# A change to a kernel

A Trainium2 kernel in raw Bass. Each change is traced through the code before it is run; then its result is given, and at the end why.

## The inputs

From the reference program:

~~~python
kernel_name = 'mk_seq_postln_d1_jaxref_r8_69b791'
~~~

The reference program's inputs, by name, type and shape:

~~~text
L0_attn_x: float32 [1, 1024, 256]
L0_attn_wq: float32 [256, 256]
L0_attn_wk: float32 [256, 64]
L0_attn_wv: float32 [256, 64]
L0_attn_wo: float32 [256, 256]
L0_ffn_router_weight: float32 [16, 256]
L0_ffn_router_bias: float32 [16]
L0_ffn_gate_up_proj: float32 [16, 256, 512]
L0_ffn_gate_up_proj_bias: float32 [16, 512]
L0_ffn_down_proj: float32 [16, 256, 256]
L0_ffn_down_proj_bias: float32 [16, 256]
~~~

## The kernel

This version passes the check below. Parts that the changes do not touch are left out, as marked.

~~~python
from contextlib import ExitStack
import numpy as np
import concourse.bass as bass
from concourse import mybir
ALU = mybir.AluOpType
ACT = mybir.ActivationFunctionType
AX = mybir.AxisListType
F32 = mybir.dt.float32
F32R = mybir.dt.float32r
BF16 = mybir.dt.bfloat16
I32 = mybir.dt.int32
U32 = mybir.dt.uint32
T, C = 1024, 256
HEADS, KV, DH = 32, 8, 8
WINDOW = 64
REP = HEADS // KV
P = 128
TILES = T // P
Q = 64
CC = C // P
FEAT = 32
GRP = 4
HALVES = KV // GRP
ROW_NEGMAX = 3 * DH
ROW_PAD = 3 * DH + 2
NEG = -1e30
E, D, TOPK = 16, 256, 4
# ... lines 28 to 32 left out
def wait_apart(eng, semaphore, value, settled, settled_value):
    eng.wait_ge(settled, settled_value)
    eng.wait_ge(semaphore, value)
def constants():
    inv = (1.0 / 10000.0 ** (np.arange(0, DH, 2, dtype=np.float32) / np.float32(DH))).astype(np.float32)
# ... lines 38 to 40 left out
    ident = np.eye(P, dtype=np.float32)
# ... lines 42 to 61 left out
def build(nc, a, out):
    with ExitStack() as ctx:
# ... lines 64 to 68 left out
        ident = sb("ident", [P, P])
# ... lines 70 to 82 left out
        logits = sb("logits", [P, TILES, E])
        router = sb("router", [P, CC, E])
        router_b = sb("router_b", [1, E])
        ones_row = sb("ones_row", [1, P])
# ... lines 87 to 109 left out
        q_t = [sb(f"q_t{p}", [P, 2, HALVES * REP, Q], F32R) for p in range(2)]
        q_max = [sb(f"q_max{p}", [P, 2, HALVES * REP, Q], F32R) for p in range(2)]
# ... lines 112 to 114 left out
        z_tile = [sb(f"z_tile{p}", [P, C]) for p in range(2)]
# ... lines 116 to 118 left out
        neg_max = sb("neg_max", [P, 8, GRP])
        max_rows = sb("max_rows", [P, 8, GRP, FEAT], F32R)
        probs = [sb(f"probs{i}", [P, 512]) for i in range(4)]
        o_tok = sb("o_tok", [P, 16, FEAT])
        o_inv = sb("o_inv", [P, 16])
        o_norm = sb("o_norm", [P, 16, DH])
        o_parts = sb("o_parts", [P, 16, FEAT], F32R)
        o_back = [sb(f"o_back{i}", [P, 16 * FEAT]) for i in range(2)]
        o_t = sb("o_t", [P, HALVES * REP, P], F32R)
# ... lines 128 to 134 left out
        zT_own = sb("zT_own", [P, CC, P])
        bank = [ctx.enter_context(nc.psum_tensor(f"bank{i}", [P, 512], F32)) for i in range(8)]
        b_mix, b_qt, b_o, b_s1, b_s2 = bank[0], bank[1:3], bank[3], bank[4:6], bank[6:8]
# ... lines 138 to 205 left out
        def ffn_tensor(pe):
# ... lines 207 to 235 left out
            def score_bias():
# ... lines 237 to 242 left out
                for b in (6, 7, 4, 5):
                    for tile in range(2):
                        t = 2 * ((b - 6) % 4) + tile
                        m = pe.matmul(bank[b][:, tile * C:(tile + 1) * C], scores_t[:, t * P:(t + 1) * P], down_b[:, :],
                                      start=True, stop=True)
                    m.then_inc(s["bias_done"], 1)
            def expert(e, i, k, first=False, last=False):
                unit(e, k, 0, 0)
                unit(e, k, 0, 1)
                if first:
# ... lines 253 to 258 left out
            pe.wait_ge(s["zT_lo_ready"], TILES)
            experts(pe, expert)
            down(E - 1, 1, 1)
        def ffn_scalar(act):
            def gelu(e, c, h, first):
                n = 4 * e + 2 * c + h
                act.wait_ge(s["gate_ready"], n + 1)
                if not (first and c == 0):
                    act.wait_ge(s["hid_ready"], n - 1)
                act.activation(glu[h][:, :], gate[h][:, :], ACT.Gelu_apprx_sigmoid).then_inc(s["glu_ready"], 1)
            def hi_of_hidden(e, c, h):
                n = 4 * e + 2 * c + h
                act.wait_ge(s["hid_ready"], n + 1)
                if not (isinstance(e, int) and e == 0):
                    act.wait_ge(s["y_done"], 4 * (e - 1) + 2 * c + 2)
                act.activation(hid_hi[c][:, h, :], hid[h][:, :], ACT.Copy).then_inc(s["hid_hi_ready"], 1)
            def split_up(e, i, k, early=False):
# ... lines 276 to 278 left out
                act.activation(w_up_hi[k][:, :, :], w_up[k][:, :, :], ACT.Copy).then_inc(s["w_up_hi_ready"], 1)
            def split_down(e, k, early=False):
                if not early:
                    act.wait_ge(s["y_done"], 4 * (e - 1))
                act.activation(w_dn_hi[k][:, :, :], w_dn[k][:, :, :], ACT.Copy).then_inc(s["w_dn_hi_ready"], 1)
            def expert(e, i, k, first=False, last=False):
                for c in range(2):
                    for h in range(2):
                        gelu(e, c, h, first)
                        hi_of_hidden(e, c, h)
                        if not last and (c, h) == (0, 0):
                            split_up(e + 1, i + k, 1 - k, first)
                        if not last and (c, h) == (0, 1):
                            split_down(e + 1, 1 - k, first)
# ... lines 293 to 297 left out
            for h in range(2):
                m = act.activation(scores_t[:, h * 512:(h + 1) * 512], bank[4 + h][0:E, :], ACT.Copy)
            m.then_inc(s["scores_t_ready"], 1)
            experts(act, expert)
        def ffn_vector(dve):
            def route_weights():
                dve.wait_ge(s["logits_ready"], TILES)
                for t in range(TILES):
                    dve.max(top_val[:, t, :], logits[:, t, :]).then_inc(s["top_done"], 1)
                dve.wait_ge(s["top_done"], TILES)
                for t in range(TILES):
                    dve.max_index(top_idx[:, t, :], top_val[:, t, :], logits[:, t, :]).then_inc(s["top_done"], 1)
                dve.tensor_tensor(top_rel[:, :, :], top_val[:, :, 0:TOPK],
                                  top_val[:, :, 0:1].broadcast_to([P, TILES, TOPK]), ALU.subtract).then_inc(s["top_rel_ready"], 1)
# ... lines 312 to 314 left out
                for r in range(TOPK):
                    m = dve.tensor_tensor(top_hot[:, :, r, :],
                                          expert_no.rearrange("p (o e) -> p o e", o=1).broadcast_to([P, TILES, E]),
                                          top_idx_f[:, :, r:r + 1].broadcast_to([P, TILES, E]), ALU.is_equal)
                m.then_inc(s["hot_ready"], 1)
                dve.wait_ge(s["top_exp_ready"], 1)
                dve.tensor_reduce(top_sum[:, :], top_exp[:, :, :], AX.X, ALU.add).then_inc(s["top_sum_ready"], 1)
# ... lines 322 to 324 left out
                dve.tensor_tensor(top_w[:, :, :], top_exp[:, :, :],
                                  top_inv[:, :].rearrange("p (t o) -> p t o", o=1).broadcast_to([P, TILES, TOPK]), ALU.mult
# ... lines 327 to 329 left out
                for r in range(TOPK):
                    m = dve.tensor_tensor(top_hot_w[:, :, r, :], top_hot[:, :, r, :],
                                          top_w[:, :, r:r + 1].broadcast_to([P, TILES, E]), ALU.mult)
                m.then_inc(s["hot_w_ready"], 1)
                dve.wait_ge(s["hot_w_ready"], 1)
                dve.tensor_reduce(scores_e[:, :, :], top_hot_w[:, :, :, :].rearrange("p t r e -> p t e r"), AX.X, ALU.add
                                  ).then_inc(s["scores_ready"], 1)
            def start_acc():
                dve.wait_ge(s["z_ready"], TILES)
                for i, b in enumerate((6, 7, 4, 5)):
                    dve.wait_ge(s["bias_done"], i + 1)
                    t = 2 * ((b - 6) % 4)
                    dve.tensor_tensor(acc[:, t:t + 2, :], bank[b][:, :].rearrange("p (t c) -> p t c", t=2), z_res[:, t:t + 2, :],
                                      ALU.add).then_inc(s["acc_ready"], 1)
                dve.wait_ge(s["acc_ready"], 4)
                dve.sem_inc(s["y_free"], 4)
            def gate_up(e, c, h, first):
                n = 4 * e + 2 * c + h
                dve.wait_ge(s["gu_done"], n + 1)
                if not (first and c == 0):
                    dve.wait_ge(s["glu_ready"], n - 1)
                dve.tensor_scalar(gate[h][:, :], bank[2 * h][:, :], up_b[:, bass.ds(e, 1), h:h + 1].rearrange("p o b -> p (o b)"),
                                  LIMIT, ALU.add, ALU.min).then_inc(s["gate_ready"], 1)
                dve.tensor_scalar(up[h][:, :], bank[2 * h + 1][:, :], up_b[:, bass.ds(e, 1), 2 + h:3 + h].rearrange("p o b -> p (o b)"),
                                  LIMIT, ALU.add, ALU.min).then_inc(s["gu_free"], 1)
                dve.wait_ge(s["gu_free"], n + 3)
                dve.tensor_scalar(up1[h][:, :], up[h][:, :], -LIMIT, 1.0, ALU.max, ALU.add).then_inc(s["up1_ready"], 1)
            def hidden(e, c, h, first=False):
# ... lines 358 to 360 left out
                if not (first and c == 0):
                    dve.wait_ge(s["hid_lo_ready"], n - 1)
                dve.tensor_tensor(hid[h][:, :], up1[h][:, :], glu[h][:, :], ALU.mult).then_inc(s["hid_ready"], 1)
            def accumulate(e, c):
                for pair in range(2):
# ... lines 366 to 368 left out
                    for tile in range(2):
                        t = 4 * c + 2 * pair + tile
                        i = dve.scalar_tensor_tensor(acc[:, t, :], bank[4 + 2 * c + pair][:, tile * C:(tile + 1) * C],
                                                     scores_e[:, t, bass.ds(e, 1)], acc[:, t, :], ALU.mult, ALU.add)
# ... lines 373 to 375 left out
            def expert(e, i, k, first=False, last=False):
                for c in range(2):
                    for h in range(2):
                        gate_up(e, c, h, first)
                        hidden(e, c, h, first)
                        if h == 0 and not first:
                            accumulate(e - 1, c)
                        if first and (c, h) == (0, 1):
# ... lines 384 to 391 left out
            def apply(c):
                dve.wait_ge(s["out_rstd_ready"], c + 1)
                for t in range(4 * c, 4 * c + 4):
                    dve.tensor_scalar(z_res[:, t, :], acc[:, t, :], out_mv[:, t, 0:1], out_rstd[:, t:t + 1],
                                      ALU.subtract, ALU.mult).then_inc(s["out_ready"], 1)
# ... lines 397 to 399 left out
            accumulate(E - 1, 0)
            finish(0)
            accumulate(E - 1, 1)
# ... lines 403 to 405 left out
        def ffn_gpsimd(pool):
            def lo_of_hidden(e, c, h):
                n = 4 * e + 2 * c + h
                pool.wait_ge(s["hid_hi_ready"], n + 1)
                pool.tensor_tensor(hid_lo[c][:, h, :], hid[h][:, :], hid_hi[c][:, h, :].bitcast(F32), ALU.subtract
                                   ).then_inc(s["hid_lo_ready"], 1)
            def split_up(e, k):
                pool.wait_ge(s["w_up_hi_ready"], e + 1)
                pool.tensor_tensor(w_up_lo[k][:, :, :], w_up[k][:, :, :], w_up_hi[k][:, :, :].bitcast(F32), ALU.subtract
                                   ).then_inc(s["w_up_ready"], 1)
            def split_down(e, k):
                pool.wait_ge(s["w_dn_hi_ready"], e + 1)
                pool.tensor_tensor(w_dn_lo[k][:, :, :], w_dn[k][:, :, :], w_dn_hi[k][:, :, :].bitcast(F32), ALU.subtract
                                   ).then_inc(s["w_ready"], 1)
            def expert(e, i, k, first=False, last=False):
# ... lines 421 to 427 left out
            def roots(c):
                t = slice(4 * c, 4 * c + 4)
                pool.wait_ge(s["out_mv_ready"], 4 * c + 4)
                pool.tensor_tensor(out_var[:, t], out_mv[:, t, 1], c_eps.broadcast_to([P, 4]), ALU.add
                                   ).then_inc(s["out_var_ready"], 1)
                pool.wait_ge(s["out_var_ready"], c + 1)
                pool.tensor_tensor(out_rstd[:, t], out_var[:, t], c_minus_half.broadcast_to([P, 4]), ALU.pow
                                   ).then_inc(s["out_rstd_ready"], 1)
            split_up(0, 0)
            split_down(0, 0)
            experts(pool, expert)
            roots(0)
            roots(1)
# ... lines 441 to 451 stand in the diff
                sp.dma_start(xT[p][:, :, :], a["x_t"].rearrange("(c p) (t n) -> p t c n", p=P, n=P)[:, t, :, :]
                             ).then_inc(s[f"xT_in{p}"], 16)
            load_tile(0, 0)
            sp.dma_start(w_qkv[:, :, :], a["w_qkv"].rearrange("(c p) n -> p c n", p=P)).then_inc(s["qkv_w_in"], 16)
# ... lines 456 to 459 left out
            sp.dma_start(ident[:, :], a["c_ident"]).then_inc(s["consts_in"], 16)
# ... lines 461 to 463 left out
            sp.dma_start(router[:, :, :], a["router_t"].rearrange("(c p) e -> p c e", p=P)).then_inc(s["router_in"], 16)
            sp.dma_start(router_b[:, :], a["router_b"]).then_inc(s["router_in"], 16)
            with sp.Fori(1, TILES // 2) as i:
# ... lines 467 to 470 left out
        @block.tensor
        def _(pe):
            def qkv(t, p):
                pe.wait_ge(s["xT_ready"], t + 1)
                n = 0
                for c in range(CC):
                    for x, w in ((xT_hi, w_qkv_hi), (xT_lo, w_qkv_hi), (xT_hi, w_qkv_lo)):
                        m = pe.matmul(b_mix[:, 0:QKV], x[p][:, c, :], w[:, c, :], start=n == 0, stop=n == 3 * CC - 1)
                        n += 1
                m.then_inc(s["qkv_done"], 1)
            def transpose_qk(t, p):
                pe.wait_ge(s["qk_lo_ready"], t + 1)
                pe.wait_ge(s["qk_dup_ready"], t + 1)
                for h in range(HALVES):
                    for j in range(REP):
                        f = (h * REP + j) * GRP
                        m = pe.transpose(b_qt[h][:, j * P:(j + 1) * P], qk_parts[p][:, f:f + GRP, :].bitcast(F32), ident[:, :])
                    m.then_inc(s["q_transposed"], 1)
                pe.wait_ge(s["v_psum_read"], t + 1)
                for h in range(HALVES):
                    f = HEADS + h * GRP
# ... lines 492 to 498 stand in the diff
                    pe.wait_ge(s["k_lead_ready"], t + 1)
                if not (early and n < 2):
                    pe.wait_ge(s["max_done"], 8 * t + n - 1)
                b = b_s1[n % 2]
                pe.matmul(b[:, :], ident_b[:, :], mask[:, 0, :], start=True, stop=False)
                j = h * REP + 2 * pp
# ... lines 505 to 522 stand in the diff
                pe.matmul(b[:, :], ident_b[:, :], mask[:, 1, :], start=True, stop=False)
                for g in range(2):
                    m = pe.matmul(b[:, g * 256:(g + 1) * 256], k_t[p][:, h * GRP + 2 * gp + g, qt * Q:qt * Q + P],
# ... lines 526 to 541 stand in the diff
                pe.wait_ge(s["o_t_ready"], 2 * t + 2)
                for j in range(HALVES * REP):
                    m = pe.matmul(b_mix[:, 0:C], o_t[:, j, :], w_o3[:, j, :], start=j == 0, stop=j == HALVES * REP - 1)
                m.then_inc(s["attn_done"], 1)
# ... lines 546 to 558 stand in the diff
                qkv(0, 0)
                pe.wait_ge(s["const_ready"], 1)
# ... lines 561 to 612 stand in the diff
        def _(act):
            def v_copies(t, p, early):
                act.wait_ge(s["rope_terms"], t + 1)
                if not early:
                    act.wait_ge(s["pv_done"], 8 * (t - 1))
                v = b_mix[:, C + KV * DH:QKV].rearrange("p (k d) -> p k d", d=DH)
                act.activation(v_own[p][:, :, 0:DH], v, ACT.Copy)
                act.activation(v_lead[p][Q:P, :, 0:DH], v[0:Q], ACT.Copy).then_inc(s["v_psum_read"], 1)
            def q_copies(t, p):
                for h in range(HALVES):
                    act.wait_ge(s["q_transposed"], 2 * t + h + 1)
                    act.activation(q_t[p][:, :, h * REP:(h + 1) * REP, :],
                                   b_qt[h][:, :].rearrange("p (j s q) -> p s j q", j=REP, s=2), ACT.Copy
                                   ).then_inc(s["q_t_ready"], 1)
            def exponentials(t, n, early):
                act.wait_ge(s["s2_done"], 8 * t + n + 1)
                if not (early and n < 4):
# ... lines 630 to 654 stand in the diff
                if not first:
                    act.wait_ge(s["v_psum_read"], t + 1)
                act.activation(v_lead[p][0:Q, :, 0:DH], (v_own[1 - p] if not first else v_zero)[Q:P, :, 0:DH], ACT.Copy
                               ).then_inc(s["v_ready"], 1)
            v_zero = v_own[1]
            def head():
# ... lines 661 to 704 stand in the diff
                    dve.wait_ge(s["k_transposed"], t - 1)
                parts = qk_parts[p]
                dve.tensor_copy(parts[:, :, 0:DH], roped[:, :, :]).then_inc(s["qk_hi_ready"], 1)
                dve.wait_ge(s["qk_hi_ready"], t + 1)
                dve.tensor_tensor(parts[:, 0:HEADS, 2 * DH:3 * DH], roped[:, 0:HEADS, :],
                                  parts[:, 0:HEADS, 0:DH].bitcast(F32), ALU.subtract)
                dve.tensor_tensor(parts[:, HEADS:QK_HEADS, DH:2 * DH], roped[:, HEADS:QK_HEADS, :],
                                  parts[:, HEADS:QK_HEADS, 0:DH].bitcast(F32), ALU.subtract).then_inc(s["qk_lo_ready"], 1)
            def k_copies(t, p, early):
                dve.wait_ge(s["k_transposed"], t + 1)
                if not early:
                    dve.wait_ge(s["s2_done"], 8 * (t - 1))
                    dve.wait_ge(s["k_lead_ready"], t)
                for h in range(HALVES):
                    m = dve.tensor_tensor(
                        k_t[p][:, h * GRP:(h + 1) * GRP, WINDOW:WINDOW + P],
                        b_mix[:, h * P:(h + 1) * P].rearrange("p (o n) -> p o n", o=1).broadcast_to([P, GRP, P]),
                        group_of.rearrange("p (g o) -> p g o", o=1).broadcast_to([P, GRP, P]), ALU.mult)
                m.then_inc(s["k_t_ready"], 1)
            def row_max(t, n):
# ... lines 725 to 770 stand in the diff
                if not first:
                    dve.wait_ge(s["z_ready"], t)
                dve.tensor_tensor(resid[:, :], b_mix[:, 0:C], x_res[:, bass.ds(t, 1), :].rearrange("p o c -> p (o c)"), ALU.add
                                  ).then_inc(s["resid_ready"], 1)
                dve.wait_ge(s["resid_ready"], t + 1)
                dve.bn_stats(stats[:, :], resid[:, :]).then_inc(s["stats_ready"], 1)
                wait_apart(dve, s["stats_ready"], t + 1, s["x_in"], 16)
                dve.bn_aggr(mean_var[:, :], stats[:, :]).then_inc(s["mean_var_ready"], 1)
            def setup():
# ... lines 780 to 782 left out
                dve.tensor_tensor(w_qkv_lo[:, :, :], w_qkv[:, :, :], w_qkv_hi[:, :, :].bitcast(F32), ALU.subtract
                                  ).then_inc(s["w_qkv_ready"], 1)
                dve.wait_ge(s["consts_in"], 80)
                dve.tensor_copy(ident_b[:, :], ident[:, :])
                dve.tensor_copy(mask[:, :, :], mask_f[:, :, :]).then_inc(s["const_ready"], 1)
                dve.wait_ge(s["presets"], 1)
            def setup_late():
                dve.wait_ge(s["o_w_in"], 16)
                dve.tensor_copy(w_o_hi[:, :, :], w_o[:, :, :]).then_inc(s["w_o_hi_ready"], 1)
                dve.wait_ge(s["w_o_hi_ready"], 1)
                dve.scalar_tensor_tensor(w_o3[:, :, :], w_o_hi[:, :, :].bitcast(F32), lo_row, w_o[:, :, :],
                                         ALU.mult, ALU.add).then_inc(s["w_o_ready"], 1)
# ... lines 795 to 825 stand in the diff
            def copy(to, from_, shape):
                return pool.tensor_tensor(to, from_, c_one.rearrange("p (a b) -> p a b", a=1).broadcast_to(shape), ALU.mult)
            def split_x(t, half_t, p, early):
                if not early:
                    pool.wait_ge(s["qkv_done"], t - 1)
                pool.wait_ge(s[f"xT_in{p}"], 16 * half_t + 16)
                copy(xT_hi[p][:, :, :], xT[p][:, :, :], [P, CC, P]).then_inc(s["xT_hi_ready"], 1)
                pool.wait_ge(s["xT_hi_ready"], t + 1)
                pool.tensor_tensor(xT_lo[p][:, :, :], xT[p][:, :, :], xT_hi[p][:, :, :].bitcast(F32), ALU.subtract
                                   ).then_inc(s["xT_ready"], 1)
            def duplicate_hi(t, p, early):
# ... lines 837 to 841 left out
                copy(parts[:, HEADS:QK_HEADS, 2 * DH:3 * DH], roped[:, HEADS:QK_HEADS, :], [P, KV, DH]
                     ).then_inc(s["qk_dup_ready"], 1)
            def carry_keys(t, p, early):
                if not early:
                    pool.wait_ge(s["s2_done"], 8 * (t - 1))
                pool.wait_ge(s["k_t_ready"], t)
                copy(k_t[p][:, :, 0:WINDOW], k_t[1 - p][:, :, P:P + WINDOW].bitcast(F32), [P, KV, WINDOW]
                     ).then_inc(s["k_lead_ready"], 1)
            def root(t):
                n = ROOT_STEPS * t
                def step(k, out_, x, y, op):
# ... lines 853 to 864 stand in the diff
                                   ALU.subtract).then_inc(s["zT_lo_ready"], 1)
            def head():
                pool.memset(ones_row[:, :], 1.0)
                for c, value in ((c_eps, EPS), (c_minus_half, -0.5), (c_minus_one, -1.0), (c_one, 1.0)):
                    pool.memset(c, value)
                for v in (*v_lead, *v_own):
                    pool.memset(v[:, :, :], 0.0)
                pool.memset(o_parts[:, :, :].bitcast(F32), 0.0)
# ... lines 873 to 878 stand in the diff
                pool.wait_ge(s["consts_in"], 80)
                for parts in qk_parts:
                    m = pool.tensor_copy(parts[:, :, 3 * DH:FEAT], qk_const[:, :, :])
                m.then_inc(s["qk_const_ready"], 1)
                pool.tensor_copy(k_t[0][:, :, 0:WINDOW],
# ... lines 884 to 899 stand in the diff
           "c_rope", "c_ident", "c_mask", "c_small", "c_qk")
def kernel(L0_attn_x, L0_attn_wq, L0_attn_wk, L0_attn_wv, L0_attn_wo, L0_ffn_router_weight, L0_ffn_router_bias,
           L0_ffn_gate_up_proj, L0_ffn_gate_up_proj_bias, L0_ffn_down_proj, L0_ffn_down_proj_bias):
# ... lines 903 to 905 left out
    wq = np.asarray(L0_attn_wq).reshape(C, HALVES, GRP, REP, DH).transpose(0, 1, 3, 2, 4).reshape(C, C)
    wo = np.asarray(L0_attn_wo).reshape(HALVES, GRP, REP, DH, C).transpose(0, 2, 1, 3, 4)
    wo3 = np.zeros((HALVES, REP, GRP, FEAT, C), wo.dtype)
    for r in range(3):
        wo3[:, :, :, r * DH:(r + 1) * DH] = wo
    gu = np.asarray(L0_ffn_gate_up_proj).reshape(E, C, D, 2).transpose(0, 1, 3, 2).reshape(E, C, 2 * D)
    gub = np.asarray(L0_ffn_gate_up_proj_bias).reshape(E, CC, P, 2).transpose(2, 0, 3, 1).reshape(P, E, 4)
    arrays = {
        "x": x, "x_t": x.T, "w_qkv": np.concatenate([wq, np.asarray(L0_attn_wk), np.asarray(L0_attn_wv)], 1),
        "w_o": wo3.reshape(HALVES * REP * P, C), "router_t": np.asarray(L0_ffn_router_weight).T,
        "router_b": np.asarray(L0_ffn_router_bias)[None, :], "w_up": gu, "w_dn": np.asarray(L0_ffn_down_proj),
# ... lines 917 to 921 left out
    out = nc.dram_tensor("out", (1, T, C), F32, kind="ExternalOutput").ap()
# ... lines 923 to 925 left out
~~~

## The check

Each version is built for the chip and then run in the instruction-level simulator with its race detector on. The run must end, and the outputs must be finite and agree with the reference within bounds. A version can fail by a data race, a semaphore race, a deadlock, NaN or inf, wrong values, a read of memory that it has not written, or a refusal by the build. The simulator fills memory that was never written with NaN and refuses most reads of bytes that still belong to an earlier tile.

## Change 1, to the kernel above

~~~diff
--- before.py
+++ after.py
@@ -441,11 +441,13 @@
         block = ctx.enter_context(nc.Block())
         def iterations(eng, head, iteration):
             head()
-            iteration(0, 0, 0, has_route=False)
-            with eng.Fori(0, TILES // 2 - 1) as i:
+            iteration(0, 0, 0, first=True, early=True)
+            iteration(1, 0, 1, early=True)
+            with eng.Fori(1, TILES // 2 - 1) as i:
+                iteration(2 * i, i, 0)
                 iteration(2 * i + 1, i, 1)
-                iteration(2 * i + 2, i + 1, 0)
-            iteration(TILES - 1, TILES // 2 - 1, 1, has_front=False)
+            iteration(TILES - 2, TILES // 2 - 1, 0, ahead=False)
+            iteration(TILES - 1, TILES // 2 - 1, 1, front=False, ahead=False)
         @block.sync
         def _(sp):
             def load_tile(t, p):
@@ -492,7 +494,7 @@
                     m = pe.transpose(b_mix[:, h * P:(h + 1) * P], qk_parts[p][:, f:f + GRP, :].bitcast(F32), ident[:, :])
                 m.then_inc(s["k_transposed"], 1)
             def scores_for_max(t, p, n, early):
-                qt, h, pp = n // 4, n // 2 % 2, n % 2
+                h, qt, pp = n // 4, n // 2 % 2, n % 2
                 if n == 0:
                     pe.wait_ge(s["q_t_ready"], 2 * t + 2)
                     pe.wait_ge(s["k_t_ready"], t + 1)
@@ -505,18 +507,16 @@
                 pe.matmul(b[:, :], q_t[p][:, qt, j:j + 2, :].rearrange("p j q -> p (j q)"),
                           k_t[p][:, h * GRP:(h + 1) * GRP, qt * Q:qt * Q + P], start=False, stop=True
                           ).then_inc(s["s1_done"], 1)
-            def transpose_max(t):
-                pe.wait_ge(s["max_rows_ready"], t + 1)
-                for h in range(HALVES):
-                    for qt in range(2):
-                        for pp in range(2):
-                            m = pe.transpose(b_qt[h][:, (2 * qt + pp) * P:(2 * qt + pp + 1) * P],
-                                             max_rows[:, qt * 4 + h * 2 + pp, :, :].bitcast(F32), ident[:, :])
-                    m.then_inc(s["max_transposed"], 1)
+            def transpose_max(t, h):
+                pe.wait_ge(s["max_rows_ready"], 2 * t + h + 1)
+                for block in range(4):
+                    m = pe.transpose(b_qt[h][:, block * P:(block + 1) * P], max_rows[:, 4 * h + block, :, :].bitcast(F32),
+                                     ident[:, :])
+                m.then_inc(s["max_transposed"], 1)
             def scores(t, p, n, early):
-                qt, h, gp = n // 4, n // 2 % 2, n % 2
-                if n == 0:
-                    pe.wait_ge(s["q_max_ready"], 2 * t + 2)
+                h, qt, gp = n // 4, n // 2 % 2, n % 2
+                if n % 4 == 0:
+                    pe.wait_ge(s["q_max_ready"], 2 * t + h + 1)
                 if not (early and n < 2):
                     pe.wait_ge(s["exp_done"], 8 * t + n - 1)
                 b = b_s2[n % 2]
@@ -526,16 +526,16 @@
                                   q_max[p][:, qt, h * REP:(h + 1) * REP, :], start=False, stop=g == 1)
                 m.then_inc(s["s2_done"], 1)
             def values(t, p, n, early):
-                qt, h, gp = n // 4, n // 2 % 2, n % 2
+                h, qt, gp = n // 4, n // 2 % 2, n % 2
                 if n == 0:
                     pe.wait_ge(s["v_ready"], t + 1)
                 if n % 4 == 0 and not (early and n == 0):
-                    pe.wait_ge(s["o_tok_ready"], 2 * t + qt)
+                    pe.wait_ge(s["o_tok_ready"], 2 * t + h)
                 pe.wait_ge(s["exp_done"], 8 * t + n + 1)
                 v = (v_lead, v_own)[qt][p]
                 for g in range(2):
                     r = (2 * gp + g) * FEAT
-                    m = pe.matmul(b_o[r:r + FEAT, h * 256:(h + 1) * 256], v[:, h * GRP + 2 * gp + g, :],
+                    m = pe.matmul(b_o[r:r + FEAT, qt * 256:(qt + 1) * 256], v[:, h * GRP + 2 * gp + g, :],
                                   probs[n % 4][:, g * 256:(g + 1) * 256], start=True, stop=True)
                 m.then_inc(s["pv_done"], 1)
             def out_proj(t):
@@ -546,13 +546,13 @@
             def transpose_z(t, p):
                 pe.wait_ge(s["z_ready"], t + 1)
                 for c in range(CC):
-                    m = pe.transpose(b_mix[:, c * P:(c + 1) * P], z_tile[p][:, c * P:(c + 1) * P], ident[:, :])
+                    m = pe.transpose(b_qt[1][:, c * P:(c + 1) * P], z_tile[p][:, c * P:(c + 1) * P], ident[:, :])
                 m.then_inc(s["z_transposed"], 1)
             def route(t):
                 pe.wait_ge(s["zT_hi_ready"], t + 1)
                 for c in range(CC):
-                    pe.matmul(b_mix[:, 0:E], zT_own[:, c, :], router[:, c, :], start=c == 0, stop=False)
-                pe.matmul(b_mix[:, 0:E], ones_row[:, :], router_b[:, :], start=False, stop=True
+                    pe.matmul(b_qt[1][:, 0:E], zT_own[:, c, :], router[:, c, :], start=c == 0, stop=False)
+                pe.matmul(b_qt[1][:, 0:E], ones_row[:, :], router_b[:, :], start=False, stop=True
                           ).then_inc(s["logits_done"], 1)
             def head():
                 pe.wait_ge(s["w_qkv_ready"], 1)
@@ -561,52 +561,63 @@
                 transpose_qk(0, 0)
                 for n in range(8):
                     scores_for_max(0, 0, n, True)
-                transpose_max(0)
+                    if n == 4:
+                        transpose_max(0, 0)
+                pe.wait_ge(s["k_t_ready"], 1)
+                qkv(1, 1)
+                transpose_max(0, 1)
                 pe.wait_ge(s["w_o_ready"], 1)
                 pe.wait_ge(s["router_in"], 32)
-            def iteration(t, half_t, p, has_route=True, has_front=True):
-                early = not has_route
-                if has_front:
-                    if has_route:
-                        pe.wait_ge(s["resid_ready"], t)
-                    else:
-                        pe.wait_ge(s["k_t_ready"], 1)
-                    qkv(t + 1, 1 - p)
-                scores(t, p, 0, early)
-                scores(t, p, 1, early)
+            def iteration(t, half_t, p, first=False, early=False, front=True, ahead=True):
+                scores(t, p, 0, first)
+                scores(t, p, 1, first)
                 for n in range(3):
-                    values(t, p, n, early)
-                    scores(t, p, n + 2, early)
-                if has_front:
+                    values(t, p, n, first)
+                    scores(t, p, n + 2, first)
+                if front:
                     transpose_qk(t + 1, 1 - p)
                 for n in range(3, 8):
-                    values(t, p, n, early)
+                    values(t, p, n, first)
                     if n + 2 < 8:
-                        scores(t, p, n + 2, early)
-                    if has_front:
-                        scores_for_max(t + 1, 1 - p, n - 3, False)
-                if has_route:
-                    if has_front:
-                        pe.wait_ge(s["k_t_ready"], t + 2)
-                    transpose_z(t - 1, 1 - p)
-                if has_front:
-                    for n in range(5, 8):
-                        scores_for_max(t + 1, 1 - p, n, False)
-                        if n == 5 and has_route:
-                            route(t - 1)
-                elif has_route:
-                    route(t - 1)
-                if has_route:
-                    pe.wait_ge(s["logits_ready"], t)
-                else:
-                    pe.wait_ge(s["k_t_ready"], 2)
-                out_proj(t)
-                if has_front:
-                    transpose_max(t + 1)
+                        scores(t, p, n + 2, first)
+                    if n == 6 and not first:
+                        if front:
+                            pe.wait_ge(s["k_t_ready"], t + 2)
+                        else:
+                            pe.wait_ge(s["resid_ready"], t - 1)
+                        out_proj(t - 1)
+                    if n > 3 and front:
+                        scores_for_max(t + 1, 1 - p, n - 4, False)
+                if not early:
+                    transpose_z(t - 2, p)
+                if front:
+                    scores_for_max(t + 1, 1 - p, 4, False)
+                    transpose_max(t + 1, 0)
+                    scores_for_max(t + 1, 1 - p, 5, False)
+                if not early:
+                    route(t - 2)
+                if ahead:
+                    if first:
+                        pe.wait_ge(s["k_t_ready"], 2)
+                    else:
+                        pe.wait_ge(s["resid_ready"], t)
+                    qkv(t + 2, p)
+                if front:
+                    scores_for_max(t + 1, 1 - p, 6, False)
+                    scores_for_max(t + 1, 1 - p, 7, False)
+                    if not early:
+                        pe.wait_ge(s["logits_ready"], t - 1)
+                    transpose_max(t + 1, 1)
             iterations(pe, head, iteration)
-            pe.wait_ge(s["resid_ready"], TILES)
+            pe.wait_ge(s["logits_ready"], TILES - 2)
+            transpose_z(TILES - 2, 0)
+            pe.wait_ge(s["resid_ready"], TILES - 1)
+            out_proj(TILES - 1)
+            route(TILES - 2)
+            pe.wait_ge(s["logits_ready"], TILES - 1)
             transpose_z(TILES - 1, 1)
             route(TILES - 1)
+            pe.wait_ge(s["resid_ready"], TILES)
             pe.wait_ge(s["logits_ready"], TILES)
             ffn_tensor(pe)
         @block.scalar
@@ -630,25 +641,26 @@
                     act.wait_ge(s["pv_done"], 8 * t + n - 3)
                 act.activation(probs[n % 4][:, :], b_s2[n % 2][:, :], ACT.Exp, scale=float(DH) ** -0.5
                                ).then_inc(s["exp_done"], 1)
-            def normalised(t, p, early):
+            def normalised(t, p):
                 act.wait_ge(s["rstd_step"], ROOT_STEPS * t + ROOT_STEPS)
                 act.activation(z_tile[p][:, :], resid[:, :], ACT.Identity, bias=shift[:, :], scale=rstd[:, :])
                 act.activation(z_res[:, bass.ds(t, 1), :].rearrange("p o c -> p (o c)"), resid[:, :], ACT.Identity,
                                bias=shift[:, :], scale=rstd[:, :]).then_inc(s["z_ready"], 1)
-            def o_copy(t, qt, early):
-                act.wait_ge(s["o_back_ready"], 2 * t + qt + 1)
-                if not early and qt == 0:
+            def o_copy(t, h, early):
+                act.wait_ge(s["o_back_ready"], 2 * t + h + 1)
+                if not early and h == 0:
                     act.wait_ge(s["attn_done"], t)
-                act.activation(o_t[:, :, qt * Q:(qt + 1) * Q], o_back[qt][:, :].rearrange("p (j q) -> p j q", q=Q), ACT.Copy
+                act.activation(o_t[:, h * REP:(h + 1) * REP, :].rearrange("p j (s q) -> p j s q", s=2),
+                               o_back[h][:, :].rearrange("p (s j q) -> p j s q", s=2, j=REP), ACT.Copy
                                ).then_inc(s["o_t_ready"], 1)
             def z_copies(t):
                 act.wait_ge(s["z_transposed"], t + 1)
-                zp = b_mix[:, 0:C].rearrange("p (c n) -> p c n", c=CC)
+                zp = b_qt[1][:, 0:C].rearrange("p (c n) -> p c n", c=CC)
                 act.activation(zT_own[:, :, :], zp, ACT.Copy).then_inc(s["zT_own_ready"], 1)
                 act.activation(zT_hi[:, :, bass.ts(t, P)], zp, ACT.Copy).then_inc(s["zT_hi_ready"], 1)
             def logits_copy(t):
                 act.wait_ge(s["logits_done"], t + 1)
-                act.activation(logits[:, bass.ds(t, 1), :], b_mix[:, 0:E].rearrange("p (o e) -> p o e", o=1), ACT.Copy
+                act.activation(logits[:, bass.ds(t, 1), :], b_qt[1][:, 0:E].rearrange("p (o e) -> p o e", o=1), ACT.Copy
                                ).then_inc(s["logits_ready"], 1)
             def front_v(t, p, first, early):
                 v_copies(t, p, early)
@@ -661,44 +673,50 @@
                 act.wait_ge(s["presets_v"], 1)
                 front_v(0, 0, True, True)
                 q_copies(0, 0)
-            def iteration(t, half_t, p, has_route=True, has_front=True):
-                early = not has_route
-                exponentials(t, 0, early)
-                exponentials(t, 1, early)
-                if has_front:
-                    front_v(t + 1, 1 - p, False, early)
+            def iteration(t, half_t, p, first=False, early=False, front=True, ahead=True):
+                exponentials(t, 0, first)
+                exponentials(t, 1, first)
+                if front:
+                    front_v(t + 1, 1 - p, False, first)
                 for n in range(2, 5):
-                    exponentials(t, n, early)
-                if has_front:
+                    exponentials(t, n, first)
+                if front:
                     q_copies(t + 1, 1 - p)
-                for n in range(5, 8):
-                    exponentials(t, n, early)
-                o_copy(t, 0, early)
-                o_copy(t, 1, early)
-                if has_route:
-                    z_copies(t - 1)
-                    logits_copy(t - 1)
-                normalised(t, p, early)
+                exponentials(t, 5, first)
+                exponentials(t, 6, first)
+                exponentials(t, 7, first)
+                o_copy(t, 0, first)
+                if not early:
+                    z_copies(t - 2)
+                if not first:
+                    normalised(t - 1, 1 - p)
+                if not early:
+                    logits_copy(t - 2)
+                o_copy(t, 1, first)
             iterations(act, head, iteration)
+            z_copies(TILES - 2)
+            logits_copy(TILES - 2)
+            normalised(TILES - 1, 1)
             z_copies(TILES - 1)
             logits_copy(TILES - 1)
             ffn_scalar(act)
         @block.vector
         def _(dve):
-            def rope_qk(t, p, early):
+            def rope_terms(t):
                 dve.wait_ge(s["qkv_done"], t + 1)
                 qk = b_mix[:, 0:QK_HEADS * DH].rearrange("p (h d) -> p h d", d=DH)
                 hd = DH // 2
                 tab = rope[:, bass.ds(t, 1), :]
                 def table(lo, n):
                     return tab[:, :, lo:lo + n].broadcast_to([P, QK_HEADS, n])
-                if not early:
-                    dve.wait_ge(s["qk_dup_ready"], t)
                 dve.tensor_tensor(rope_a[:, :, :], qk, table(0, DH), ALU.mult)
                 dve.tensor_tensor(rope_b[:, :, 0:hd], qk[:, :, hd:DH], table(DH, hd), ALU.mult)
                 dve.tensor_tensor(rope_b[:, :, hd:DH], qk[:, :, 0:hd], table(DH + hd, hd), ALU.mult
                                   ).then_inc(s["rope_terms"], 1)
+            def rope_qk(t, p, early):
                 dve.wait_ge(s["rope_terms"], t + 1)
+                if not (isinstance(t, int) and t == 0):
+                    dve.wait_ge(s["qk_dup_ready"], t)
                 dve.tensor_tensor(roped[:, :, :], rope_a[:, :, :], rope_b[:, :, :], ALU.add).then_inc(s["rope_sum"], 1)
                 dve.wait_ge(s["rope_sum"], t + 1)
                 if not early:
@@ -725,46 +743,38 @@
                 dve.wait_ge(s["s1_done"], 8 * t + n + 1)
                 dve.tensor_reduce(neg_max[:, n, :], b_s1[n % 2][:, :].rearrange("p (g k) -> p g k", g=GRP),
                                   AX.X, ALU.max, negate=True).then_inc(s["max_done"], 1)
-            def max_parts(t, first):
-                dve.wait_ge(s["max_done"], 8 * t + 8)
+            def max_parts(t, h, first):
+                dve.wait_ge(s["max_done"], 8 * t + 4 * h + 4)
                 if not first:
-                    dve.wait_ge(s["max_transposed"], 2 * t)
-                dve.tensor_copy(max_rows[:, :, :, ROW_NEGMAX:ROW_NEGMAX + 1], neg_max[:, :, :].rearrange("p n (g o) -> p n g o", o=1)
-                                ).then_inc(s["max_hi_ready"], 1)
-                dve.wait_ge(s["max_hi_ready"], t + 1)
-                dve.tensor_tensor(max_rows[:, :, :, ROW_NEGMAX + 1:ROW_NEGMAX + 2],
-                                  neg_max[:, :, :].rearrange("p n (g o) -> p n g o", o=1),
-                                  max_rows[:, :, :, ROW_NEGMAX:ROW_NEGMAX + 1].bitcast(F32), ALU.subtract
+                    dve.wait_ge(s["max_transposed"], 2 * t + h - 1)
+                rows, value = max_rows[:, 4 * h:4 * h + 4], neg_max[:, 4 * h:4 * h + 4, :].rearrange("p n (g o) -> p n g o", o=1)
+                dve.tensor_copy(rows[:, :, :, ROW_NEGMAX:ROW_NEGMAX + 1], value).then_inc(s["max_hi_ready"], 1)
+                dve.wait_ge(s["max_hi_ready"], 2 * t + h + 1)
+                dve.tensor_tensor(rows[:, :, :, ROW_NEGMAX + 1:ROW_NEGMAX + 2], value,
+                                  rows[:, :, :, ROW_NEGMAX:ROW_NEGMAX + 1].bitcast(F32), ALU.subtract
                                   ).then_inc(s["max_rows_ready"], 1)
-            def add_max(t, p, early):
-                for h in range(HALVES):
-                    dve.wait_ge(s["max_transposed"], 2 * t + h + 1)
-                    if not early and h == 0:
-                        dve.wait_ge(s["s2_done"], 8 * (t - 1))
-                    dve.tensor_tensor(q_max[p][:, :, h * REP:(h + 1) * REP, :],
-                                      b_qt[h][:, :].rearrange("p (s j q) -> p s j q", s=2, j=REP),
-                                      q_t[p][:, :, h * REP:(h + 1) * REP, :].bitcast(F32), ALU.add
-                                      ).then_inc(s["q_max_ready"], 1)
-            def normalise(t, qt, first):
-                n = 2 * t + qt
-                dve.wait_ge(s["pv_done"], 8 * t + 4 * qt + 4)
+            def add_max(t, p, h, early):
+                dve.wait_ge(s["max_transposed"], 2 * t + h + 1)
+                if not early and h == 0:
+                    dve.wait_ge(s["s2_done"], 8 * (t - 1))
+                dve.tensor_tensor(q_max[p][:, :, h * REP:(h + 1) * REP, :],
+                                  b_qt[h][:, :].rearrange("p (s j q) -> p s j q", s=2, j=REP),
+                                  q_t[p][:, :, h * REP:(h + 1) * REP, :].bitcast(F32), ALU.add
+                                  ).then_inc(s["q_max_ready"], 1)
+            def take_values(t, h, first):
+                n = 2 * t + h
+                dve.wait_ge(s["pv_done"], 8 * t + 4 * h + 4)
+                if not (first and h == 0):
+                    dve.wait_ge(s["o_norm_ready"], n)
                 dve.transpose(o_tok[:, :, :].rearrange("p b f -> p (b f)"), b_o[:, :]).then_inc(s["o_tok_ready"], 1)
                 dve.wait_ge(s["o_tok_ready"], n + 1)
                 dve.reciprocal(o_inv[:, :], o_tok[:, :, DH]).then_inc(s["o_inv_ready"], 1)
-                dve.wait_ge(s["o_inv_ready"], n + 1)
-                dve.tensor_tensor(o_norm[:, :, :], o_tok[:, :, 0:DH],
-                                  o_inv[:, :].rearrange("p (b o) -> p b o", o=1).broadcast_to([P, 16, DH]), ALU.mult
-                                  ).then_inc(s["o_norm_ready"], 1)
-                dve.wait_ge(s["o_norm_ready"], n + 1)
-                dve.tensor_copy(o_parts[:, :, 0:DH], o_norm[:, :, :]).then_inc(s["o_hi_ready"], 1)
-                dve.tensor_copy(o_parts[:, :, 2 * DH:3 * DH], o_norm[:, :, :])
-                dve.wait_ge(s["o_hi_ready"], n + 1)
-                dve.tensor_tensor(o_parts[:, :, DH:2 * DH], o_norm[:, :, :], o_parts[:, :, 0:DH].bitcast(F32), ALU.subtract
-                                  ).then_inc(s["o_parts_ready"], 1)
+            def give_back(t, h, first):
+                n = 2 * t + h
                 dve.wait_ge(s["o_parts_ready"], n + 1)
                 if not first:
                     dve.wait_ge(s["o_t_ready"], n - 1)
-                dve.transpose(o_back[qt][:, :], o_parts[:, :, :].rearrange("p b f -> p (b f)").bitcast(F32)
+                dve.transpose(o_back[h][:, :], o_parts[:, :, :].rearrange("p b f -> p (b f)").bitcast(F32)
                               ).then_inc(s["o_back_ready"], 1)
             def residual(t, first):
                 dve.wait_ge(s["attn_done"], t + 1)
@@ -795,31 +805,51 @@
                 dve.wait_ge(s["x_in"], 16)
             def head():
                 setup()
+                rope_terms(0)
                 rope_qk(0, 0, True)
                 setup_late()
                 k_copies(0, 0, True)
                 for n in range(8):
                     row_max(0, n)
-                max_parts(0, True)
-                add_max(0, 0, True)
-            def iteration(t, half_t, p, has_route=True, has_front=True):
-                first = not has_route
-                if has_front:
+                    if n == 3:
+                        max_parts(0, 0, True)
+                    if n == 5:
+                        add_max(0, 0, 0, True)
+                max_parts(0, 1, True)
+                rope_terms(1)
+                add_max(0, 0, 1, True)
+            def iteration(t, half_t, p, first=False, early=False, front=True, ahead=True):
+                if front:
                     rope_qk(t + 1, 1 - p, first)
+                take_values(t, 0, first)
+                if front:
                     k_copies(t + 1, 1 - p, first)
-                normalise(t, 0, first)
-                if has_front:
-                    for n in range(8):
-                        row_max(t + 1, n)
-                        if n == 4:
-                            normalise(t, 1, first)
-                    max_parts(t + 1, False)
-                else:
-                    normalise(t, 1, first)
-                residual(t, first)
-                if has_front:
-                    add_max(t + 1, 1 - p, first)
+                    row_max(t + 1, 0)
+                    row_max(t + 1, 1)
+                give_back(t, 0, first)
+                if front:
+                    row_max(t + 1, 2)
+                if not first:
+                    residual(t - 1, early)
+                if front:
+                    row_max(t + 1, 3)
+                    max_parts(t + 1, 0, False)
+                take_values(t, 1, first)
+                if front:
+                    row_max(t + 1, 4)
+                    add_max(t + 1, 1 - p, 0, first)
+                    row_max(t + 1, 5)
+                give_back(t, 1, first)
+                if front:
+                    row_max(t + 1, 6)
+                    row_max(t + 1, 7)
+                    max_parts(t + 1, 1, False)
+                if ahead:
+                    rope_terms(t + 2)
+                if front:
+                    add_max(t + 1, 1 - p, 1, first)
             iterations(dve, head, iteration)
+            residual(TILES - 1, False)
             ffn_vector(dve)
         @block.gpsimd
         def _(pool):
@@ -853,12 +883,22 @@
                     pool.tensor_tensor(out_, x, y, op).then_inc(s["rstd_step"], 1)
                     pool.wait_ge(s["rstd_step"], n + k)
                 pool.wait_ge(s["mean_var_ready"], t + 1)
-                if not (isinstance(t, int) and t == 0):
-                    pool.wait_ge(s["z_ready"], t)
                 step(1, var_eps[:, :], mean_var[:, 1:2], c_eps, ALU.add)
                 step(2, rstd[:, :], var_eps[:, :], c_minus_half, ALU.pow)
                 step(3, mean_rstd[:, :], mean_var[:, 0:1], rstd[:, :], ALU.mult)
                 step(4, shift[:, :], mean_rstd[:, :], c_minus_one, ALU.mult)
+            def normalise(t, h, first):
+                n = 2 * t + h
+                inv = o_inv[:, :].rearrange("p (b o) -> p b o", o=1).broadcast_to([P, 16, DH])
+                pool.wait_ge(s["o_inv_ready"], n + 1)
+                if not (first and h == 0):
+                    pool.wait_ge(s["o_back_ready"], n)
+                for part in (0, 2):
+                    pool.tensor_tensor(o_parts[:, :, part * DH:(part + 1) * DH], o_tok[:, :, 0:DH], inv, ALU.mult)
+                pool.tensor_tensor(o_norm[:, :, :], o_tok[:, :, 0:DH], inv, ALU.mult).then_inc(s["o_norm_ready"], 1)
+                pool.wait_ge(s["o_norm_ready"], n + 1)
+                pool.tensor_tensor(o_parts[:, :, DH:2 * DH], o_norm[:, :, :], o_parts[:, :, 0:DH].bitcast(F32), ALU.subtract
+                                   ).then_inc(s["o_parts_ready"], 1)
             def lo_of_z(t):
                 pool.wait_ge(s["zT_hi_ready"], t + 1)
                 pool.tensor_tensor(zT_lo[:, :, bass.ts(t, P)], zT_own[:, :, :], zT_hi[:, :, bass.ts(t, P)].bitcast(F32),
@@ -873,6 +913,7 @@
                 pool.memset(max_rows[:, :, :, :].bitcast(F32), 0.0).then_inc(s["presets"], 1)
                 pool.wait_ge(s["presets"], 1)
                 split_x(0, 0, 0, True)
+                split_x(1, 0, 1, True)
                 for v in (*v_lead, *v_own):
                     m = pool.memset(v[:, :, DH:DH + 1], 1.0)
                 m.then_inc(s["presets_v"], 1)
@@ -884,16 +925,21 @@
                                  key_pad.rearrange("p (k o) -> p k o", o=1).broadcast_to([P, KV, WINDOW])
                                  ).then_inc(s["k_lead_ready"], 1)
                 duplicate_hi(0, 0, True)
-            def iteration(t, half_t, p, has_route=True, has_front=True):
-                first = not has_route
-                if has_front:
-                    split_x(t + 1, half_t + p, 1 - p, first)
+            def iteration(t, half_t, p, first=False, early=False, front=True, ahead=True):
+                if front:
                     duplicate_hi(t + 1, 1 - p, first)
                     carry_keys(t + 1, 1 - p, first)
-                if has_route:
-                    lo_of_z(t - 1)
-                root(t)
+                normalise(t, 0, first)
+                if ahead:
+                    split_x(t + 2, half_t + 1, p, False)
+                if not first:
+                    root(t - 1)
+                normalise(t, 1, first)
+                if not early:
+                    lo_of_z(t - 2)
             iterations(pool, head, iteration)
+            lo_of_z(TILES - 2)
+            root(TILES - 1)
             lo_of_z(TILES - 1)
             ffn_gpsimd(pool)
 _INPUTS = ("x", "x_t", "w_qkv", "w_o", "router_t", "router_b", "w_up", "w_dn", "up_b", "down_b",
~~~

### Trace

1. Hunks in order.
- `iterations`: tiles 0 and 1 peeled, `Fori(1, 3)` covers tiles 2 to 5, tiles 6 and 7 peeled.
- PE scores, `transpose_max` and `values`: n now runs h-major; b_o columns are indexed by qt; `max_rows` is handled in halves.
- `transpose_z` and `route` move from b_mix to b_qt[1].
- PE order: `qkv` two tiles ahead, `out_proj` one behind, z work two behind.
- ACT: `o_copy` per h with new views; z work delayed.
- DVE: `rope_terms` split off; `max_parts` and `add_max` per h; `take_values` and `give_back` replace `normalise`.
- Pool: takes the normalisation (`o_tok`, `o_inv`, `o_norm`, `o_parts`); `root` loses its `z_ready` wait; `split_x` runs one tile earlier.

2. Loop counts. `Fori(1, 3)` gives i=1, 2, so t=2, 3, 4, 5. With 0, 1, 6 and 7 peeled, every tile appears once. `split_x(t + 2, half_t + 1, p)` at t=2 is tile 4 with half 2, slot 0, waiting for 48 on xT_in0: right. The sp loop body is left out. Head `split_x(1, 0, 1)` needs 16 on xT_in1; its load line is not printed.

3. b_mix: can PE overwrite data still being read? Head: `qkv(1,1)` waits `k_t_ready` 1, after `v_psum_read` 1 in `transpose_qk(0)`. At t=0, `qkv(2)` waits `k_t_ready` 2. At t=3, `out_proj(2)` waits `k_t_ready` 5, so the key copies of tile 4 are done; `qkv(5)` waits `resid_ready` 3, which is `residual(2)`. At t=7, `out_proj(6)` waits `resid_ready` 6; in the tail `out_proj(7)` waits 7. `v_copies(t+1)` waits `rope_terms` t+2, keeping ACT off DVE's reads of the bank. Each turn of the bank is ordered.

4. b_qt. `transpose_qk(t+1)` follows `scores(t, 4)`, which waits `q_max_ready` 2t+2, so both `add_max` reads are over. `transpose_z(t-2)` follows `scores_for_max(t+1, 0)`, whose `q_t_ready` wait covers `q_copies`. `transpose_max(t+1, 1)` waits `logits_ready` t-1. At t=7 the previous reader of b_qt[1] is `add_max(7, h=1)`, covered by `q_max_ready` 16.

5. Deadlock? In the head PE issues max scores 0 to 4, then needs `max_rows_ready` 1; DVE produces it after row_max 3. PE then issues 5, 6, 7 and `qkv(1,1)`, and needs `max_rows_ready` 2; DVE gives it before `rope_terms(1)`. At t=3: DVE `take_values(3,0)` needs `pv_done` 28, reached after `transpose_qk(4)`; row_max 0 and 1 come from PE n=4, 5; `give_back` needs Pool `normalise(3,0)`; `residual(2)` needs `out_proj(2)` at n=6. PE's `logits_ready` 2 comes from `logits_copy(1)`, after `normalised(2)`, fed by `root(2)`. Every producer precedes its consumer, so no cycle appears.

6. Moved normalisation. With n=2t+h, `take_values` waits `o_norm_ready` n before replacing `o_tok` and `o_inv`; Pool waits `o_back_ready` n before replacing `o_parts`; `give_back` waits `o_parts_ready` n+1 and `o_t_ready` n-1, exactly the previous copy of the same half. Pool operands are all SBUF, legal because Pool touches no PSUM. Each Pool read stays in its own partitions and the subtract waits `o_norm_ready`.

7. Removed `z_ready` wait in `root(t)`: could `shift` change under ACT? `mean_var_ready` t+1 follows `residual(t)`, which waits `z_ready` t. `residual(0, early)` has the first flag at t=1. That chain closes it.

8. `max_parts(t, h)` waits `max_transposed` 2t+h-1: for t=1, h=0 this is 1, tile 0 half 0; for h=1 it is 2. Right.

9. `zT_own`: ACT writes it in `z_copies`, Pool reads it in `lo_of_z`. Is the old read finished? At t=3, `z_copies(1)` follows `o_copy(3,0)`, whose `o_back_ready` 7 needs Pool `normalise(3,0)`, later in Pool's order than `lo_of_z(0)`. The tail differs. Pool at t=7 runs `normalise(7,1)` and then `lo_of_z(5)`. ACT runs `o_copy(7,1)`, which needs only `normalise(7,1)`, and then `z_copies(6)`, waiting only `z_transposed` 7. PE reaches that through `logits_ready` 6 and `z_ready` 7, neither from `lo_of_z(5)`. The write of tile 6 and the read of tile 5 are unordered: a data race. `z_copies(7)` is covered, since `root(7)` follows `lo_of_z(6)`.

10. `o_copy` shapes. b_o columns are now (s, j, q): `b_o[r:r + FEAT, qt * 256:(qt + 1) * 256]` with (j, q) inside. The two 32-block transposes preserve this, so `o_back[h]` is (s j q). The source view `"p (s j q) -> p s j q"` is [128, 2, 4, 64]. The destination `o_t[:, h * REP:(h + 1) * REP, :]` is [128, 4, 128], and `"p j (s q) -> p j s q"` makes it [128, 4, 2, 64]. The named dimensions differ in order and size: 2x4 against 4x2.

11. What follows from step 10? Both sides hold 512 elements per partition. Streamed by count, destination block (j=0, s=1) receives source block (s=0, j=1): another head's output for the wrong queries, hence wrong attention. If elementwise operands must agree in shape, the build stops. The printed elementwise code matches shapes everywhere, even with pure unit-dimension views: `logits_copy` adds an `o` dimension and `normalised` folds one, while matmul mixes 2-D and 3-D operands freely. That points to a shape check on ACT operands, though the Trainium skill does not say.

12. Weighing. A pass would need both the operand mismatch and the tail race to be harmless, and the mismatch is wrong under either reading. A shape refusal comes first of all, at build. Failing that, the unordered `zT_own` access in the tail would be reported, and the permuted heads would follow as wrong values. The forecast is a refusal by the build on `o_copy`, with the race as the close alternative.

Verdict before the run: the build refuses it (chance of passing: 3 in 100).

### Result

The version failed with a data race.

~~~text
RaceCondition: Single-core race (core 0)
WRITE(zT_own) without proper synchronization with prior op READ(zT_own) which is Pool instruction #160, but this WRITE is only synchronized with Pool instructions through #159.
Prior Instruction I-3504 :  PL TensorTensor wait:S[zT_hi_ready]>=6 out=[dt.float32r@zT_lo_set+640:[[2048, 128], [1024, 2], [1, 128]]] in=[dt.float32@zT_own_set:[[256, 128], [1, 256]], dt.float32@zT_hi_set+640:[[2048, 128], [1024, 2], [1, 128]]] op=AluOpType.subtract  update:S[zT_lo_ready]++1
Current Instruction I-1942 : ACT Activation wait:S[z_transposed]>=7 out=[dt.float32@zT_own_set:[[256, 128], [1, 256]]] in=[dt.float32@bank2_set:[[512, 128], [1, 256]], 0, 1, 0] func=ActivationFunctionType.Copy  update:S[zT_own_ready]++1
~~~

## Why change 1 failed

Another version passed the same check. Against the failing version:

~~~diff
--- before.py
+++ after.py
@@ -653,8 +653,10 @@
                 act.activation(o_t[:, h * REP:(h + 1) * REP, :].rearrange("p j (s q) -> p j s q", s=2),
                                o_back[h][:, :].rearrange("p (s j q) -> p j s q", s=2, j=REP), ACT.Copy
                                ).then_inc(s["o_t_ready"], 1)
-            def z_copies(t):
+            def z_copies(t, tail=False):
                 act.wait_ge(s["z_transposed"], t + 1)
+                if tail:
+                    act.wait_ge(s["zT_lo_ready"], t)
                 zp = b_qt[1][:, 0:C].rearrange("p (c n) -> p c n", c=CC)
                 act.activation(zT_own[:, :, :], zp, ACT.Copy).then_inc(s["zT_own_ready"], 1)
                 act.activation(zT_hi[:, :, bass.ts(t, P)], zp, ACT.Copy).then_inc(s["zT_hi_ready"], 1)
@@ -694,10 +696,10 @@
                     logits_copy(t - 2)
                 o_copy(t, 1, first)
             iterations(act, head, iteration)
-            z_copies(TILES - 2)
+            z_copies(TILES - 2, tail=True)
             logits_copy(TILES - 2)
             normalised(TILES - 1, 1)
-            z_copies(TILES - 1)
+            z_copies(TILES - 1, tail=True)
             logits_copy(TILES - 1)
             ffn_scalar(act)
         @block.vector
~~~

The failing pair is in the tail. At t=7 Pool runs `normalise(t, 1, first)` and then `lo_of_z(t - 2)`, tile 5, which reads `zT_own` (wait `zT_hi_ready` >= 6, offset 640 = 5·128). ACT's `o_copy(7, 1)` reaches back only to `normalise(7, 1)`. ACT then runs `z_copies(TILES - 2)`, which waits only for `z_transposed` >= 7. PE's chain to that value goes through `logits_ready` 6 and `z_ready` 7, whose `root(6)` precedes `lo_of_z(5)` on Pool. ACT is therefore ordered through Pool #159, while the read is #160.

Before the change, `normalised(t)` waited for `root(t)`, issued after `lo_of_z(t - 1)`, and preceded `z_copies(t)`. That covered the tail as well.

The first hunk adds `act.wait_ge(s["zT_lo_ready"], t)`. The second passes `tail=True`. With t=6, six increments mean that tiles 0 to 5 have been read, which is a cure. For t=7 the wait repeats an order that `root(7)` already gave.

The rule comes from the message, and the Trainium skill's big-picture page says the same: engines are ordered only by semaphores. A chip could be harmed, because a late Pool read would take tile 6 for tile 5 (not run).

The trace in hindsight. Step 12 ranked wrongly. Step 9 had already derived the reported race exactly, with right numbers. Step 12 then turned "That points to a shape check on ACT operands" into a forecast. A consistent habit in the printed shapes is not a builder rule. The race rested on printed waits alone and should have ranked above it.

The passing version keeps the same `o_copy`, so the refusal is refuted. Step 12's "wrong under either reading" fell too: the check accepts that version's values. The fault lies in step 10, which misquotes the source view. The diff prints `"p (s j q) -> p j s q"`, which gives [128, 4, 2, 64], the same as the destination. Each source block (s, j) lands at (j, s) as intended, so there is neither a mismatch to refuse nor a permutation of heads, and step 11's argument falls with it.

To carry over. When a software pipeline is made deeper, recheck each single-buffered tile in the peeled tail: the loop's cover for a write-after-read may come from a later instruction of the reading engine that the tail does not wait for. Rank such a derived race above a build rule that no source states.
